# A change to a kernel

A Trainium2 kernel in raw Bass. Each change is traced through the code before it is run; then its result is given, and at the end why.

## The inputs

From the reference program:

~~~python
kernel_name = 'mk_flamingo_gated_d2_seqx_r4_f5c8e8'
~~~

The reference program's inputs, by name, type and shape:

~~~text
x: float32 [4, 512, 256]
ctx_1024: float32 [4, 512, 256]
mask_BxS2_bk1: bool [4, 512]
mask_SxS2_fk1: float32 [512, 512]
g_xattn: float32 [2]
g_ffn: float32 [2]
L0_xattn_relative_bias: float32 [1, 16, 512, 512]
L0_xattn_Wq: float32 [256, 256]
L0_xattn_bq: float32 [256]
L0_xattn_Wk: float32 [256, 256]
L0_xattn_bk: float32 [256]
L0_xattn_Wv: float32 [256, 256]
L0_xattn_bv: float32 [256]
L0_xattn_Wo: float32 [256, 256]
L0_xattn_bo: float32 [256]
L0_ffn_Wp1: float32 [256, 128]
L0_ffn_bp1: float32 [128]
L0_ffn_Wp2: float32 [128, 8]
L0_ffn_bp2: float32 [8]
L0_ffn_W1: float32 [8, 256, 512]
L0_ffn_b1: float32 [8, 512]
L0_ffn_W2: float32 [8, 512, 256]
L0_ffn_b2: float32 [8, 256]
L0_ffn_Wo: float32 [256, 256]
L0_ffn_bo: float32 [256]
L1_xattn_Wq: float32 [256, 256]
L1_xattn_bq: float32 [256]
L1_xattn_Wk: float32 [256, 256]
L1_xattn_bk: float32 [256]
L1_xattn_Wv: float32 [256, 256]
L1_xattn_bv: float32 [256]
L1_xattn_Wo: float32 [256, 256]
L1_xattn_bo: float32 [256]
L1_ffn_gate_w: float32 [8, 256]
L1_ffn_experts_gate_up: float32 [8, 704, 256]
L1_ffn_experts_down: float32 [8, 256, 352]
L1_ffn_shared_gate_w: float32 [704, 256]
L1_ffn_shared_up_w: float32 [704, 256]
L1_ffn_shared_down_w: float32 [256, 704]
L1_ffn_shared_expert_gate_w: float32 [1, 256]
~~~

## The kernel

This version passes the check below. Parts that the changes do not touch are left out, as marked.

~~~python
from contextlib import ExitStack
import concourse.bass as bass
from concourse import mybir
ALU = mybir.AluOpType
ACT = mybir.ActivationFunctionType
F32 = mybir.dt.float32
F32R = mybir.dt.float32r
U32 = mybir.dt.uint32
U8 = mybir.dt.uint8
I32 = mybir.dt.int32
P = 128
HP = P // 2
B, S, D = 4, 512, 256
H, DH = 16, 16
N = B * S
DC = D // P
TT = N // P
QT = S // P
# ... lines 19 to 21 left out
HG = 4
# ... lines 23 to 25 left out
EPS = 1e-5
NEG = -1.0e30
ACT_FIRST, ACT_PLAIN, ACT_EXTRA, EXTRA_HEAD = (0, 2), (0,), (0, 2), 2
MASK_C = -1000000000.0
RUNS = {1: [(0, 0, 2), (2 * DH, 0, 1)], 0: [(0, 0, 1), (DH, 0, 1), (2 * DH, 1, 1)]}
KS = 2 * DH
PARTS = 8
BIAS_SLOTS = HG + 1
STORED = 32 * (4 * B // PARTS)
EARLY = 2
SLOT_TILES = -(-(2 * TT + E1 - 1) // 4) * 4
# ... lines 37 to 45 left out
SHARED_LOADS = [16 * (len(SHARED_COLS[h]) + len(SHARED_ROWS[h])) for h in range(2)]
def chunks(n):
    return [(a, min(P, n - a)) for a in range(0, n, P)]
# ... lines 49 to 78 stand in the diff
    eng.dma_start(at.bias[slot], src[hg * HG + j]).then_inc(at.bias_loaded[slot], 16)
def load_operand(eng, at, dram, per_head_bias, which, hg, b, batches=1):
    dst = at.ks if which else at.qs
    for row, first, count in RUNS[which]:
        row += 1 if per_head_bias and row == KS else 0
        src = dram.qk[which, :, first:first + count, :, b * S:(b + batches) * S].rearrange(
            "(g j h) s d t -> g h (s d) j t", j=HG // 2, h=2)
        for half in range(2):
            rows = slice(half * HP + row, half * HP + row + count * DH)
            eng.dma_start(dst[rows, :, b % 2:b % 2 + batches, :].rearrange("p j b t -> p j (b t)").bitcast(F32),
                          src[hg, half].bitcast(F32)).then_inc(at.qk_loaded[b % 2], 16)
def load_keymask(eng, at, dram, b, batches=1):
    src = dram.keymask[b:b + batches, :].rearrange("b t -> (b t)").unsqueeze(0).unsqueeze(1)
    for half in range(2):
        eng.dma_start(at.ks[half * HP + KS:half * HP + KS + 1, :, b % 2:b % 2 + batches, :].rearrange(
            "p j b t -> p j (b t)").bitcast(F32), src.to_broadcast([1, HG // 2, batches * S]).bitcast(F32)
                      ).then_inc(at.qk_loaded[b % 2], 16)
def load_qk(eng, at, dram, per_head_bias, hg, b):
    for which in range(2):
# ... lines 98 to 161 stand in the diff
            pool.wait_ge(consts, 5)
        @block.tensor
        def _(pe):
# ... lines 165 to 172 stand in the diff
                        last = nc.tensor.matmul(sb.ps[:, 4 + v % 4, i * D:(i + 1) * D],
                                                w.cT[:, c, t * P:(t + 1) * P], w.v[:, c, :],
                                                start=(c == 0), stop=(c == DC - 1))
                last.then_inc(v_done, 1)
# ... lines 177 to 184 stand in the diff
                        if c == 0:
                            pe.wait_ge(norm_done, t + 1)
                        last = nc.tensor.transpose(sb.ps[:, 4 + 2 * (g % 2) + c, i * P:(i + 1) * P],
                                                   sb.tok[:, t, c * P:(c + 1) * P], sb.ident[:, :])
                last.then_inc(turned, 1)
            def project(n):
                which, mo, b = place(n)
                if which == 0:
                    pe.wait_ge(xT_kept, b + 1)
                else:
                    pe.wait_ge(ld.ctx[b], 16)
                if n >= 4:
                    pe.wait_ge(low_done, n - 3)
                src = w.cT if which else sb.xT
                for c in range(DC):
                    last = nc.tensor.matmul(sb.ps[:, n % 4, :], w.qk[:, which, c, mo * P:(mo + 1) * P],
                                            src[:, c, b * S:(b + 1) * S], start=(c == 0), stop=(c == DC - 1))
                last.then_inc(proj_done, 1)
# ... lines 203 to 210 stand in the diff
            pe.wait_ge(q_scaled, 2)
            project(NK)
            project(NK + 1)
            turn(2)
# ... lines 215 to 240 stand in the diff
                                     sb.ps[:, 4 + 2 * (g % 2):6 + 2 * (g % 2), :], ACT.Copy).then_inc(xT_kept, 1)
# ... lines 242 to 332 stand in the diff
    LOADS = 2 * (len(RUNS[0]) + len(RUNS[1])) + (2 if per_head_bias else 0)
    qk_loaded, bias_loaded = at.qk_loaded, at.bias_loaded
    scores_done = sem(tag + "scores_done")
# ... lines 336 to 346 left out
    GROUPS = H // HG
    M = HG * B
    def groups(eng, body):
        for hg in range(GROUPS):
# ... lines 351 to 367 left out
    for place, (n, k) in enumerate(pool_order):
# ... lines 369 to 393 left out
    with nc.Block() as block:
        @block.sync
        def _(sp):
            def zero_slots(hg):
                sp.wait_ge(at.zeros_ready, 2)
                rows = slice(hg * SLOT_TILES // GROUPS, (hg + 1) * SLOT_TILES // GROUPS)
                dst = dram.xs.rearrange("(r p) d -> p r d", p=P)[:, rows, :]
                sp.dma_start(dst[:, :, 0:D], sb.zeros[:, :].unsqueeze(1).to_broadcast([P, SLOT_TILES // GROUPS, D])
                             ).then_inc(zeroed, 16)
                sp.dma_start(dst[:, :, D:DW], sb.spare[:, rows, :].bitcast(F32)).then_inc(zeroed, 16)
            def next_bias(hg, j):
                past = (hg + 1) * HG + j - BIAS_SLOTS
                if past >= 0:
# ... lines 407 to 420 stand in the diff
                if not last:
                    sp.wait_ge(scores_done, (hg * 4 + 4) * 16 + 16)
                    load_qk(sp, at, dram, per_head_bias, hg + 1, 0)
                    for j in range(1, HG if per_head_bias else 0):
                        next_bias(hg, j)
            groups(sp, body)
        @block.tensor
        def _(pe):
            pe.nop().then_inc(scores_done, 32)
            def scores(u):
                for n, k in order[u:u + 2]:
                    hg, b, j = n // M, n % M // HG, n % HG
                    place = tile_place[at_order[n, k]]
# ... lines 434 to 436 left out
                    if place >= 3:
                        pe.wait_ge(*ring[place - 3])
                    rows = slice(j % 2 * HP, j % 2 * HP + KEPT)
                    nc.tensor.matmul(sb.ps[:, ring_bank(place), :],
                                     at.qs[rows, j // 2, b % 2, k * P:(k + 1) * P],
                                     at.ks[rows, j // 2, b % 2, :], start=True, stop=True).then_inc(scores_done, 1)
            def turn(hg, m):
                pe.wait_ge(less_max, act_upto[hg * M + m])
                pe.wait_ge(pool_less_max, pool_upto[hg * M + m])
                for kt in range(QT):
                    if kt % 2 == 0:
                        pe.wait_ge(exp1 if kt else exp0, hg * M + m + 1)
                    for qt in range(QT):
                        for r in range(2):
                            rows, col = slice(r * HP, (r + 1) * HP), (kt % 2 * QT + qt) * HP
# ... lines 452 to 456 left out
            def values(hg, b, kt):
                if kt == 0:
                    pe.wait_ge(exp_first, hg * B + b + 1)
                else:
                    pe.wait_ge(exp1 if kt >= 2 else exp0, hg * M + HG * b + HG + 1)
# ... lines 462 to 471 left out
            def turn_out(hg, b):
                pe.wait_ge(out_kept, hg * B + b + 2)
                place = out_place[hg * B + b]
                pe.wait_ge(*ring[place - 3])
# ... lines 476 to 481 left out
            def body(hg, first, last):
                for m in range(M):
# ... lines 484 to 487 left out
                    early, late = between(hg * M + m)
# ... lines 489 to 502 left out
        def _(dve):
            dve.nop().then_inc(biased, 2)
            dve.nop().then_inc(out_done, 1)
            def add_bias(u):
                n, k = order[u]
                hg, b, j = n // M, n % M // HG, n % HG
                bias = hg * HG + j if per_head_bias else 0
                if per_head_bias and b == 0 and k == 0:
                    dve.wait_ge(bias_loaded[bias % BIAS_SLOTS], (bias // BIAS_SLOTS + 1) * 16)
# ... lines 512 to 514 left out
                nc.vector.tensor_tensor_reduce(
                    at.s[n % 4][:, k, :], sb.ps[:, ring_bank(tile_place[u]), :], at.bias[bias % BIAS_SLOTS][:, k, :],
                    -1.0, 3.0e38, ALU.add, ALU.min, at.nmax[:, n % 4, k:k + 1]).then_inc(biased, 1)
            def turned_out(hg, b):
                return sb.ps[:, ring_bank(out_place[hg * B + b]), :].rearrange("p (t j w) -> p t j w", t=QT, j=HG)
            def invert_sums(hg, b):
                dve.wait_ge(out_turned, hg * B + b + 2)
                dve.wait_ge(out_done, hg * B + b + 1)
                nc.vector.reciprocal(at.rsum[:, :, :], turned_out(hg, b)[:, :, :, DH]).then_inc(sums_ready, 1)
            def normalise(hg, b):
                dve.wait_ge(sums_ready, hg * B + b + 1)
                dst = sb.tok[:, b * QT:(b + 1) * QT, 0:D].rearrange("p t (g f) -> p g t f", g=GROUPS)
                nc.vector.tensor_tensor(
                    dst[:, bass.ds(hg, 1), :, :].rearrange("p g t (j d) -> p (g t) j d", j=HG),
                    turned_out(hg, b)[:, :, :, 0:DH], at.rsum[:, :, :].unsqueeze(3).to_broadcast([P, QT, HG, DH]),
                    ALU.mult).then_inc(out_done, 1)
            for u in range(AHEAD):
                add_bias(u)
            def body(hg, first, last):
                for m in range(M):
                    b, j = m // HG, m % HG
                    u = tiles_issued(hg * M + m)
                    early, late = between(hg * M + m)
# ... lines 538 to 551 left out
        def _(act):
            act.nop().then_inc(exp0, 1)
            act.nop().then_inc(exp1, 1)
            act.nop().then_inc(out_kept, 1)
# ... lines 556 to 561 left out
            def exps(hg, m, half, done):
                act.wait_ge(turned, (hg * M + m) * 2 + half + 1 + 8)
                nc.scalar.activation(at.pT[:, slot(m // HG, m % HG), 2 * half:2 * half + 2, :],
                                     sb.ps[:, 2 + 2 * half:4 + 2 * half, :], ACT.Exp).then_inc(done, 1)
            def exps_by_key_tile(hg, m):
                act.wait_ge(turned, (hg * M + m) * 2 + 1 + 8)
                for kt, done in ((0, exp_first), (1, exp0)):
                    cols = slice(kt * QT * HP, (kt + 1) * QT * HP)
                    nc.scalar.activation(at.pT[:, slot(m // HG, m % HG), 0:2, cols],
                                         sb.ps[:, 2:4, cols], ACT.Exp).then_inc(done, 1)
            def keep_out(hg, b):
                act.wait_ge(av_done, hg * B + b + 1 + 2)
# ... lines 574 to 584 stand in the diff
                        subtract_max(1)
                    if j == HG - 1:
                        exps_by_key_tile(hg, m)
# ... lines 588 to 596 left out
        def _(pool):
            pool.nop().then_inc(turned, 8)
            pool.nop().then_inc(av_done, 2)
            pool.nop().then_inc(out_turned, 1)
            def subtract_max(n, k):
                pool.wait_ge(biased, at_order[n, k] + 1 + 2)
                s = at.s[n % 4][:, k, :]
                nc.gpsimd.tensor_tensor(s, at.nmax[:, n % 4, k:k + 1].to_broadcast([P, S]), s,
                                        ALU.subtract).then_inc(pool_less_max, 1)
            def keep_values(hg, b):
                pool.wait_ge(av_done, hg * B + b + 1)
                src = sb.v[:, b * QT:(b + 1) * QT, :].rearrange("p t (g f) -> p g t f", g=GROUPS)
                nc.gpsimd.tensor_copy(
                    at.vq[:, b % 2, :, :, 0:DH],
                    src[:, bass.ds(hg, 1), :, :].rearrange("p g t (j d) -> p (g t) j d", j=HG)).then_inc(v_ready, 1)
# ... lines 612 to 622 left out
def output_phase(nc, sem, sb, w, tag, args, m):
    tok_turned, tok_kept = sem(tag + "tok_turned"), sem(tag + "tok_kept")
    bias_added, proj_done, added = sem(tag + "bias_added"), sem(tag + "proj_done"), sem(tag + "added")
    stats_done, mv_done, var_ready = sem(tag + "stats_done"), sem(tag + "mv_done"), sem(tag + "var_ready")
    std_ready, rstd_ready = sem(tag + "std_ready"), sem(tag + "rstd_ready")
    norm_done, turned, xT_kept = sem(tag + "norm_done"), sem(tag + "turned"), sem(tag + "xT_kept")
# ... lines 629 to 634 left out
    with nc.Block() as block:
# ... lines 636 to 640 left out
        def _(pe):
# ... lines 642 to 651 left out
            def turn_normed(g):
                pe.wait_ge(norm_done, B * (g + 1))
                if g >= 2:
                    pe.wait_ge(xT_kept, g - 1)
# ... lines 656 to 658 left out
            def project(g):
                pe.wait_ge(tok_kept, g + 1)
                for v in range(2):
# ... lines 662 to 668 left out
                    last.then_inc(proj_done, 1)
            def gate_logits(g):
                pe.wait_ge(xT_kept, g + 1)
# ... lines 672 to 712 left out
        def _(act):
# ... lines 714 to 718 left out
            def root(g):
                act.wait_ge(var_ready, g + 1)
                nc.scalar.activation(sb.std[:, B * g:B * (g + 1)], sb.rstd[:, B * g:B * (g + 1)],
                                     ACT.Sqrt).then_inc(std_ready, 1)
# ... lines 723 to 740 left out
        def _(dve):
            def add(g):
# ... lines 743 to 748 left out
            def statistics(g):
                for b in range(B):
                    if b % 2 == 0:
                        dve.wait_ge(added, 2 * g + b // 2 + 1)
                    nc.vector.bn_stats(sb.stats[:, B * g + b, :], tile_of(sb.x, g)[:, b, :]).then_inc(stats_done, 1)
                for b in range(B):
                    dve.wait_ge(stats_done, B * g + b + 1)
                    nc.vector.bn_aggr(sb.mv[:, B * g + b, :], sb.stats[:, B * g + b, :]).then_inc(mv_done, 1)
                dve.wait_ge(mv_done, B * (g + 1))
                nc.vector.tensor_scalar(sb.rstd[:, B * g:B * (g + 1)], sb.mv[:, B * g:B * (g + 1), 1], EPS, None,
                                        ALU.add).then_inc(var_ready, 1)
            def normalise(g):
                dve.wait_ge(std_ready, g + 1)
                nc.vector.reciprocal(sb.rstd[:, B * g:B * (g + 1)], sb.std[:, B * g:B * (g + 1)]).then_inc(rstd_ready, 1)
                dve.wait_ge(rstd_ready, g + 1)
                dve.wait_ge(tok_turned, g + 1)
                for b in range(B):
                    k = B * g + b
                    nc.vector.tensor_scalar(tile_of(sb.tok, g)[:, b, 0:D], tile_of(sb.x, g)[:, b, :], sb.mv[:, k, 0:1],
                                            sb.rstd[:, k:k + 1], ALU.subtract, ALU.mult).then_inc(norm_done, 1)
# ... lines 769 to 774 left out
def middle_phase(nc, sem, sb, w, at, a, dram, f, ld, stored, cleared, tag):
    turned, kept = sem(tag + "turned"), sem(tag + "kept")
    bias_added, o_done, added = sem(tag + "bias_added"), sem(tag + "o_done"), sem(tag + "added")
    stats_done, mv_done, var_ready = sem(tag + "stats_done"), sem(tag + "mv_done"), sem(tag + "var_ready")
    std_ready, rstd_ready, norm_done = sem(tag + "std_ready"), sem(tag + "rstd_ready"), sem(tag + "norm_done")
# ... lines 780 to 785 left out
    d_done, down_kept, v_copied = sem(tag + "d_done"), sem(tag + "down_kept"), sem(tag + "v_copied")
    hid_scaled, hid_added, consts = sem(tag + "hid_scaled"), sem(tag + "hid_added"), sem(tag + "consts")
    head_done, low_done = sem(tag + "head_done"), sem(tag + "low_done")
# ... lines 789 to 794 left out
        after = [key[2 * b], key[2 * b + 1]] + (query[b - 1] if b else []) + (query[b] if b == B - 1 else [])
# ... lines 796 to 809 left out
    def part_rows(use, part):
        which, b, mo = use
        return dram.qk[1 if which == "k" else 0, mo * H // 2:(mo + 1) * H // 2, part, :, b * S:(b + 1) * S].bitcast(F32)
    def bias_of(use):
        which = 1 if use[0] == "k" else 0
        return w.bqk[:, which, use[2]:use[2] + 1]
    with nc.Block() as block:
        @block.sync
        def _(sp):
# ... lines 819 to 823 left out
            L = "L1_xattn_"
# ... lines 825 to 839 left out
            def store(m):
                sp.wait_ge(low_done, m + 1)
                sp.dma_start(part_rows(cuts[m], 1), sb.parts[:, m % PARTS, 1, :].bitcast(F32)
                             ).then_inc(stored[m % PARTS], 16)
# ... lines 844 to 1041 left out
            def root(k):
                rows = slice(QT * (k % B), QT * (k % B + 1))
                act.wait_ge(var_ready, k + 1)
                nc.scalar.activation(sb.std[:, rows], sb.rstd[:, rows], ACT.Sqrt).then_inc(std_ready, 1)
# ... lines 1046 to 1054 left out
            def head(use):
                m = cuts.index(use)
                act.wait_ge(u_done, u_order.index(use) + 1)
                if m >= PARTS:
                    act.wait_ge(stored[m % PARTS], 32 * (m // PARTS))
                nc.scalar.activation(sb.parts[:, m % PARTS, 0, :], sb.ps[:, u_bank(use), :], ACT.Identity,
                                     bias=bias_of(use)).then_inc(head_done, 1)
                act.wait_ge(head_done, m + 1)
                act.dma_start(part_rows(use, 0), sb.parts[:, m % PARTS, 0, :].bitcast(F32)).then_inc(stored[m % PARTS], 16)
# ... lines 1064 to 1115 left out
            def statistics(k):
                b = k % B
                for i in range(QT):
                    if i % 2 == 0:
                        dve.wait_ge(added, 2 * k + i // 2 + 1)
                    nc.vector.bn_stats(sb.stats[:, QT * b + i, :], sb.x[:, QT * b + i, :]).then_inc(stats_done, 1)
                for i in range(QT):
                    dve.wait_ge(stats_done, QT * k + i + 1)
                    nc.vector.bn_aggr(sb.mv[:, QT * b + i, :], sb.stats[:, QT * b + i, :]).then_inc(mv_done, 1)
                dve.wait_ge(mv_done, QT * (k + 1))
                nc.vector.tensor_scalar(sb.rstd[:, QT * b:QT * (b + 1)], sb.mv[:, QT * b:QT * (b + 1), 1], EPS, None,
                                        ALU.add).then_inc(var_ready, 1)
            def normalise(k):
                b = k % B
                dve.wait_ge(std_ready, k + 1)
                nc.vector.reciprocal(sb.rstd[:, QT * b:QT * (b + 1)], sb.std[:, QT * b:QT * (b + 1)]).then_inc(rstd_ready, 1)
                dve.wait_ge(rstd_ready, k + 1)
                dve.wait_ge(turned, k + 1)
                if k >= B:
                    dve.wait_ge(hid_scaled, 2 * (b + 1))
                for t in range(QT * b, QT * (b + 1)):
                    nc.vector.tensor_scalar(sb.tok[:, t, 0:D], sb.x[:, t, :], sb.mv[:, t, 0:1], sb.rstd[:, t:t + 1],
                                            ALU.subtract, ALU.mult).then_inc(norm_done, 1)
# ... lines 1139 to 1145 left out
            def keep_v(v):
                dve.wait_ge(d_done, d_order.index(("v", v)) + 1)
                nc.vector.tensor_tensor(
                    sb.v[:, 2 * v:2 * v + 2, :], sb.ps[:, d_bank(("v", v)), :].rearrange("p (a d) -> p a d", a=2),
                    w.bv[:, :].unsqueeze(1).to_broadcast([P, 2, D]), ALU.add).then_inc(v_copied, 1)
# ... lines 1151 to 1157 left out
            def cut_parts(use):
                m = cuts.index(use)
                dve.wait_ge(head_done, m + 1)
                if m >= PARTS:
                    dve.wait_ge(stored[m % PARTS], 32 * (m // PARTS))
                nc.vector.scalar_tensor_tensor(sb.parts[:, m % PARTS, 1, :], sb.ps[:, u_bank(use), :], bias_of(use),
                                               sb.parts[:, m % PARTS, 0, :], ALU.add, ALU.subtract).then_inc(low_done, 1)
# ... lines 1165 to 1219 left out
def mixture_phase(nc, sem, sb, m, args, scr, zeroed, out):
# ... lines 1221 to 1234 left out
    xT_kept = sem("xT_kept")
# ... lines 1236 to 1266 left out
    with nc.Block() as block:
# ... lines 1268 to 1518 left out
        def _(dve):
# ... lines 1520 to 1594 left out
            def shared_product(half, b, i):
                k, g, rows = shared_tile(half, b, i), half * B + b, shared_rows(half, i)
# ... lines 1597 to 1613 left out
            def expert_add(b):
                dve.wait_ge(x_added, b * QT + QT)
                dve.wait_ge(y_summed, b + 1)
                rows = slice(QT * b, QT * (b + 1))
# ... lines 1618 to 1627 left out
            def prod(it, u):
                dve.wait_ge(silu_done, it * 4 + (u + 1))
                dve.wait_ge(h_turned, it * 4 + (u + 1))
                nc.vector.tensor_tensor(m.hs[:, u % 2, 0:I1], m.gs[:, u % 2, :], sb.ps[:, 2 * (u % 2) + 1, 0:I1],
                                        ALU.mult).then_inc(prod_done, 1)
            def keep_y(it, u):
                dve.wait_ge(down_done, it * 4 + (u + 1 + 2))
                dve.wait_ge(id_kept, it * 4 + (u + 1 + 4))
                nc.vector.tensor_scalar(m.y[:, u, :], sb.ps[:, 6 + u % 2, 0:D], m.id[:, u, 1:2].bitcast(F32), None,
                                        ALU.mult).then_inc(y_kept, 1)
# ... lines 1638 to 1659 left out
def build(nc, a, out):
    ctx = ExitStack()
    with ctx:
        names = [0]
        layer_sems, used = [ctx.enter_context(ExitStack())], []
        def sem(name):
            used.append(layer_sems[0].enter_context(nc.semaphore(name)))
            return used[-1]
        def buffers(stack):
            def made(name, shape, dt):
                names[0] += 1
                return stack.enter_context(nc.sbuf_tensor(f"{name}_{names[0]}", shape, dt))
            return made
        def dram(name, shape, dt):
            return nc.dram_tensor(name, shape, dt, kind="Internal").ap()
        sb, buf = Names(), buffers(ctx)
        sb.x = buf("x", [P, TT, D], F32)
        sb.tok = buf("tok", [P, TT, DW], F32)
        sb.xT = buf("xT", [P, DC, N], F32)
        sb.ident = buf("ident", [P, P], F32)
        sb.stats = buf("stats", [P, TT, 6], F32)
        sb.mv = buf("mv", [P, TT, 2], F32)
        sb.std = buf("std", [P, TT], F32)
        sb.rstd = buf("rstd", [P, TT], F32)
        sb.gates = buf("gates", [P, 4], F32)
        sb.rawg = buf("rawg", [P, 4], F32)
        sb.gate03 = buf("gate03", [P, 1], F32)
        sb.warm = buf("warm", [P, 2], F32)
        sb.zeros = buf("zeros", [P, D], F32)
        sb.spare = buf("spare", [P, SLOT_TILES, DW - D], I32)
        sb.ps = ctx.enter_context(nc.psum_tensor("ps", [P, 8, 512], F32))
        aw = Names()
        aw.o = buf("o", [P, DC, D], F32)
        aw.bo = buf("bo", [P, D], F32)
        scratch = Names()
        scratch.keymask = dram("keymask_scratch", [B, S], F32R)
        scratch.xs = dram("slots_in", [SLOT_TILES * P, DW], F32)
        scratch.ys = dram("slots_out", [2 * N + SLOT_TILES * P, D], F32)
        scratch.qk = [dram(f"qk_scratch{i}", [2, H, 2, DH, N], F32R) for i in range(2)]
        def input_loads(layer):
            ld, made = Names(), lambda name: ctx.enter_context(nc.semaphore(f"L{layer}_{name}_loaded"))
            ld.k, ld.bk, ld.v, ld.q, ld.o, ld.mask, ld.gates = [made(s) for s in ("k", "bk", "v", "q", "o", "mask", "gates")]
            ld.x, ld.ctx = [made(f"x{b}") for b in range(B)], [made(f"ctx{b}") for b in range(B)]
            return ld
        def attention_buffers(layer, at, made):
            sb.v = made("v", [P, TT, D], F32)
            bias = made("bias", [P, HG if layer == 0 else 1, QT, S], F32)
            at.bias = [bias[:, i, :, :] for i in range(HG if layer == 0 else 1)]
# ... lines 1708 to 1725 stand in the diff
                at.qk_loaded = [sem(f"qk_loaded{i}") for i in range(2)]
            at.bias_loaded = [sem(f"bias_loaded{j}") for j in range(BIAS_SLOTS if layer == 0 else 0)]
# ... lines 1728 to 1737 stand in the diff
                at.pT = buf("pT", [P, 2 * HG - 1, QT, S], F32)
# ... lines 1739 to 1753 stand in the diff
                if layer == 0:
                    f, buf = Names(), buffers(fm)
                    f.wp1 = buf("wp1", [P, DC, NAV], F32)
# ... lines 1757 to 1774 left out
                    next_dr.qk = scratch.qk[1]
                    stored = [ctx.enter_context(nc.semaphore(f"L1_stored{i}")) for i in range(PARTS)]
                    at.qk_loaded = [ctx.enter_context(nc.semaphore(f"L1_qk_loaded{i}")) for i in range(2)]
                    at.zeros_ready = ctx.enter_context(nc.semaphore("zeros_ready"))
                    first_layer, cleared = layer_sems[0], list(used)
# ... lines 1780 to 1786 stand in the diff
                    m.lgT = buf("lgT", [P, S], F32)
                    m.lg = buf("lg", [P, TT, E1 + 1], F32)
                    m.top = buf("top", [P, TT, 8], F32)
                    m.e = buf("e", [P, TT, E1], F32)
                    m.sum = buf("sum", [P, TT], F32)
                    m.rsum = buf("rsum", [P, TT], F32)
# ... lines 1793 to 1831 left out
                    output_phase(nc, sem, sb, aw, "o1_", a, m)
# ... lines 1833 to 1835 left out
    for half in range(2):
# ... lines 1837 to 1839 left out
    for place, h, src, n in SHARED_COLS[half]:
# ... lines 1841 to 1888 left out
~~~

## The check

Each version is built for the chip and then run in the instruction-level simulator with its race detector on. The run must end, and the outputs must be finite and agree with the reference within bounds. A version can fail by a data race, a semaphore race, a deadlock, NaN or inf, wrong values, a read of memory that it has not written, or a refusal by the build. The simulator fills memory that was never written with NaN and refuses most reads of bytes that still belong to an earlier tile. The race detector takes semaphore waits and drains, with what follows from them, as order. Queue order serves between TensorE's matmuls and transposes, except in the row-tile case below; on another engine it does not order a compute instruction's write after an earlier compute instruction's read, whatever the distance. It also counts as data races, when nothing orders them, two engines on one PSUM bank and 32-partition quadrant, reads included; two matmuls from different row tiles of one tiling mode into one bank and quadrant; and two Pool instructions in which different Q7 cores both read or both write the same 16 partitions, the cores being counted from each operand's start partition. A wait on an engine's compute instruction covers its earlier compute instructions. Most reads of SBUF or PSUM bytes last written under another tensor's name are refused, padding included.

## Change 1, to the kernel above

~~~diff
--- before.py
+++ after.py
@@ -49,30 +49,25 @@
 def load_context(eng, w, a, ld, b):
     eng.dma_start(w.cT[:, :, b * S:(b + 1) * S],
                   a["ctxT"].rearrange("(c p) n -> p c n", p=P)[:, :, b * S:(b + 1) * S]).then_inc(ld.ctx[b], 16)
-def load_rest(eng, sb, w, at, a, layer, ld):
-    L = f"L{layer}_xattn_"
+def load_rest(eng, sb, w, a, ld):
+    L = "L0_xattn_"
+    def load_x(b):
+        eng.dma_start(sb.x[:, QT * b:QT * (b + 1), :], a["x"][b].rearrange("(p t) d -> p t d", p=P)
+                      ).then_inc(ld.x[b], 16)
     eng.dma_start(w.qk[:, 1, :, :], a[L + "Wk"].rearrange("(c p) n -> p c n", p=P)).then_inc(ld.k, 16)
-    if layer == 0:
-        eng.dma_start(sb.rawg[:, 0:2], a["g_xattn"].partition_broadcast(P)).then_inc(ld.gates, 16)
-        eng.dma_start(sb.rawg[:, 2:4], a["g_ffn"].partition_broadcast(P)).then_inc(ld.gates, 16)
-        for b in range(B):
-            eng.dma_start(sb.x[:, QT * b:QT * (b + 1), :], a["x"][b].rearrange("(p t) d -> p t d", p=P)
-                          ).then_inc(ld.x[b], 16)
-            if b == 0:
-                load_context(eng, w, a, ld, 2)
+    load_x(0)
+    load_context(eng, w, a, ld, 2)
+    for b in range(1, B):
+        load_x(b)
+    eng.dma_start(w.bqk[:, 0, :], a[L + "bq"]).then_inc(ld.q, 16)
+    eng.dma_start(w.qk[:, 0, :, :], a[L + "Wq"].rearrange("(c p) n -> p c n", p=P)).then_inc(ld.q, 16)
+    eng.dma_start(w.m8[:, :], a["keymask"]).then_inc(ld.mask, 16)
     eng.dma_start(w.v[:, :, :], a[L + "Wv"].rearrange("(c p) n -> p c n", p=P)).then_inc(ld.v, 16)
     eng.dma_start(w.bv[:, :], a[L + "bv"].partition_broadcast(P)).then_inc(ld.v, 16)
-    if layer == 0:
-        eng.dma_start(w.m8[:, :], a["keymask"]).then_inc(ld.mask, 16)
-    eng.dma_start(w.bqk[:, 0, :], a[L + "bq"]).then_inc(ld.q, 16)
-    eng.dma_start(w.qk[:, 0, :, :], a[L + "Wq"].rearrange("(c p) n -> p c n", p=P)).then_inc(ld.q, 16)
+    eng.dma_start(sb.rawg[:, 0:2], a["g_xattn"].partition_broadcast(P)).then_inc(ld.gates, 16)
+    eng.dma_start(sb.rawg[:, 2:4], a["g_ffn"].partition_broadcast(P)).then_inc(ld.gates, 16)
     eng.dma_start(w.bo[:, :], a[L + "bo"].partition_broadcast(P)).then_inc(ld.o, 16)
     eng.dma_start(w.o[:, :, :], a[L + "Wo"].rearrange("(c p) n -> p c n", p=P)).then_inc(ld.o, 16)
-    if layer == 0:
-        for j in range(2):
-            load_bias(eng, at, a["bias"], 0, j)
-    else:
-        eng.dma_start(at.bias[0], a["mask"].rearrange("(p t) k -> p t k", p=P)).then_inc(ld.mask, 16)
 def load_bias(eng, at, bias_dram, hg, j):
     slot = (hg * HG + j) % BIAS_SLOTS
     src = bias_dram.rearrange("h (p t) k -> h p t k", p=P)
@@ -98,64 +93,73 @@
         load_operand(eng, at, dram, per_head_bias, which, hg, b)
     if per_head_bias:
         load_keymask(eng, at, dram, b)
-def projection_phase(nc, sem, sb, w, at, a, dram, layer, ld, tag):
+def projection_phase(nc, sem, sb, w, at, a, dram, ld, tag):
     mask_kept, mask_stored = sem(tag + "mask_kept"), sem(tag + "mask_stored")
     consts, gates_ready, q_scaled = sem(tag + "consts"), sem(tag + "gates_ready"), sem(tag + "q_scaled")
     stats_done, mv_done, var_ready = sem(tag + "stats_done"), sem(tag + "mv_done"), sem(tag + "var_ready")
     std_ready, rstd_ready = sem(tag + "std_ready"), sem(tag + "rstd_ready")
     norm_done, turned, xT_kept = sem(tag + "norm_done"), sem(tag + "turned"), sem(tag + "xT_kept")
-    proj_done, head_done = sem(tag + "proj_done"), sem(tag + "head_done")
-    low_done = sem(tag + "low_done")
-    stored = [sem(tag + f"stored{i}") for i in range(PARTS)]
+    proj_done, head_done, low_done = sem(tag + "proj_done"), sem(tag + "head_done"), sem(tag + "low_done")
+    v_done, v_copied = sem(tag + "v_done"), sem(tag + "v_copied")
     NK = DC * B
-    at.stored, at.loaded_ahead, at.joint_load = stored, 2, True
-    v_done, v_copied = sem(tag + "v_done"), sem(tag + "v_copied")
     NT = 2 * NK
     NV = TT // 2
+    KEY_EARLY, KEY_LATE, QUERY_EARLY, QUERY_LATE = (0, 1), (2, 3), (4, 5), (6, 7)
+    home = {g: i for i, g in enumerate(KEY_EARLY + QUERY_EARLY + KEY_LATE + QUERY_LATE[:1])}
+    LAST, FIRST = QUERY_LATE[-1], KEY_EARLY[0]
+    home[LAST] = home[FIRST]
+    stored = [sem(tag + f"stored{g}") for g in range(NT // 2)]
+    at.loaded_ahead, at.joint_load = 2, True
+    at.stored_early = [(stored[g], 32) for g in KEY_EARLY + QUERY_EARLY]
+    at.stored_late = [(stored[g], 32) for g in KEY_LATE + QUERY_LATE]
     def place(n):
-        if n < NK:
-            return 1, n % DC, n // DC
-        return 0, n % NK // B, n % B
-    def part_rows(n, part):
-        which, mo, b = place(n)
-        return dram.qk[which, mo * H // 2:(mo + 1) * H // 2, part, :, b * S:(b + 1) * S].bitcast(F32)
+        return 1 if n < NK else 0, n % NK // B, n % B
+    def part(n, i):
+        return sb.parts[:, home[n // 2], i, n % 2, :]
+    def store(eng, g, i):
+        which, mo, b = place(2 * g)
+        rows = dram.qk[which, mo * H // 2:(mo + 1) * H // 2, i, :, b * S:(b + 2) * S]
+        eng.dma_start(rows.bitcast(F32), sb.parts[:, home[g], i, :, :].rearrange("p b t -> p (b t)").bitcast(F32)
+                      ).then_inc(stored[g], 16)
     with nc.Block() as block:
         @block.sync
         def _(sp):
-            if layer == 0:
-                load_rest(sp, sb, w, at, a, layer, ld)
-                sp.wait_ge(mask_kept, 1)
-                sp.dma_start(dram.keymask.bitcast(F32), w.mf[:, :].bitcast(F32)).then_inc(mask_stored, 16)
-            for n in range(NT):
-                if n == NK:
-                    sp.wait_ge(mask_stored, 16)
-                    load_keymask(sp, at, dram, 0, 2)
-                    for b in range(2):
-                        sp.wait_ge(stored[DC * b], 32)
-                    load_operand(sp, at, dram, True, 1, 0, 0, 2)
-                if n == NK + B:
-                    sp.wait_ge(consts, 3)
-                    for b in range(2):
-                        sp.wait_ge(stored[(NK + b) % PARTS], 32 * ((NK + b) // PARTS + 1))
-                    load_operand(sp, at, dram, True, 0, 0, 0, 2)
-                sp.wait_ge(low_done, n + 1)
-                sp.dma_start(part_rows(n, 1), sb.parts[:, n % PARTS, 1, :].bitcast(F32)).then_inc(stored[n % PARTS], 16)
+            load_rest(sp, sb, w, a, ld)
+            def store_low(g):
+                sp.wait_ge(low_done, 2 * g + 2)
+                store(sp, g, 1)
+            store_low(0)
+            store_low(1)
+            sp.wait_ge(mask_kept, 1)
+            sp.dma_start(dram.keymask.bitcast(F32), w.mf[:, :].bitcast(F32)).then_inc(mask_stored, 16)
+            sp.wait_ge(mask_stored, 16)
+            load_keymask(sp, at, dram, 0, 2)
+            sp.wait_ge(stored[0], 32)
+            load_operand(sp, at, dram, True, 1, 0, 0, 2)
+            sp.wait_ge(consts, 3)
+            store_low(4)
+            sp.wait_ge(stored[4], 32)
+            load_operand(sp, at, dram, True, 0, 0, 0, 2)
+            for j in range(2):
+                load_bias(sp, at, a["bias"], 0, j)
+            store_low(5)
+            for j in range(2, HG):
+                load_bias(sp, at, a["bias"], 0, j)
+            for g in KEY_LATE + QUERY_LATE:
+                store_low(g)
             sp.wait_ge(ld.o, 32)
         @block.gpsimd
         def _(pool):
-            if layer == 0:
-                nc.gpsimd.memset(sb.ident[:, :], 0.0).then_inc(consts, 1)
-                pool.wait_ge(consts, 1)
-                nc.gpsimd.affine_select(out=sb.ident[:, :], in_=sb.ident[:, :], compare_op=ALU.not_equal, fill=1.0,
-                                        base=0, pattern=[[-1, P]], channel_multiplier=1).then_inc(consts, 1)
-                pool.wait_ge(consts, 2)
-                for half in range(2):
-                    ones = at.qs[half * HP + KS:half * HP + KS + 1, :, :, :]
-                    fill = nc.gpsimd.memset(ones.bitcast(F32), 1.0)
-                fill.then_inc(consts, 1)
-                pool.wait_ge(consts, 3)
-            else:
-                pool.nop().then_inc(consts, 3)
+            nc.gpsimd.memset(sb.ident[:, :], 0.0).then_inc(consts, 1)
+            pool.wait_ge(consts, 1)
+            nc.gpsimd.affine_select(out=sb.ident[:, :], in_=sb.ident[:, :], compare_op=ALU.not_equal, fill=1.0,
+                                    base=0, pattern=[[-1, P]], channel_multiplier=1).then_inc(consts, 1)
+            pool.wait_ge(consts, 2)
+            for half in range(2):
+                ones = at.qs[half * HP + KS:half * HP + KS + 1, :, :, :]
+                fill = nc.gpsimd.memset(ones.bitcast(F32), 1.0)
+            fill.then_inc(consts, 1)
+            pool.wait_ge(consts, 3)
             nc.gpsimd.memset(at.vq[:, :, :, :, :], 0.0).then_inc(consts, 1)
             pool.wait_ge(consts, 4)
             nc.gpsimd.memset(at.vq[:, :, :, :, DH:DH + 1], 1.0).then_inc(consts, 1)
@@ -165,8 +169,9 @@
             def project_v(v):
                 if v == 0:
                     pe.wait_ge(ld.v, 32)
-                if v >= NV // 2:
-                    pe.wait_ge(xT_kept, 3 + (v - NV // 2) // 2)
+                    pe.wait_ge(xT_kept, B)
+                if v >= 4:
+                    pe.wait_ge(v_copied, v - 3)
                 for i in range(2):
                     t = 2 * v + i
                     for c in range(DC):
@@ -177,8 +182,6 @@
             def turn(g):
                 if g >= 2:
                     pe.wait_ge(xT_kept, g - 1)
-                else:
-                    pe.wait_ge(v_copied, 2 * g + 2)
                 for c in range(DC):
                     for i in range(QT):
                         t = QT * g + i
@@ -203,8 +206,6 @@
             pe.wait_ge(ld.k, 16)
             for n in range(NK):
                 project(n)
-            for v in range(NV // 2):
-                project_v(v)
             pe.wait_ge(consts, 2)
             turn(0)
             turn(1)
@@ -215,26 +216,30 @@
             turn(3)
             for n in range(NK + 2, NT):
                 project(n)
-            for v in range(NV // 2, NV):
+            for v in range(NV):
                 project_v(v)
         @block.scalar
         def _(act):
-            if layer == 0:
-                load_context(act, w, a, ld, 0)
-                act.dma_start(w.bqk[:, 1, :], a["L0_xattn_bk"]).then_inc(ld.bk, 16)
-                load_context(act, w, a, ld, 1)
-                load_context(act, w, a, ld, 3)
-                act.wait_ge(consts, 2)
+            load_context(act, w, a, ld, 0)
+            act.dma_start(w.bqk[:, 1, :], a["L0_xattn_bk"]).then_inc(ld.bk, 16)
+            load_context(act, w, a, ld, 1)
+            load_context(act, w, a, ld, 3)
+            act.wait_ge(consts, 2)
             nc.scalar.activation(sb.warm[:, 0:1], sb.ident[:, 0:1], ACT.Sqrt)
             def head(n):
                 which, mo, b = place(n)
                 act.wait_ge(proj_done, n + 1)
-                if n >= PARTS:
-                    act.wait_ge(stored[n % PARTS], 32 * (n // PARTS))
-                nc.scalar.activation(sb.parts[:, n % PARTS, 0, :], sb.ps[:, n % 4, :], ACT.Identity,
+                if n == 2 * LAST:
+                    act.wait_ge(stored[FIRST], 32)
+                nc.scalar.activation(part(n, 0), sb.ps[:, n % 4, :], ACT.Identity,
                                      bias=w.bqk[:, which, mo:mo + 1]).then_inc(head_done, 1)
-                act.wait_ge(head_done, n + 1)
-                act.dma_start(part_rows(n, 0), sb.parts[:, n % PARTS, 0, :].bitcast(F32)).then_inc(stored[n % PARTS], 16)
+            def store_head(g):
+                act.wait_ge(head_done, 2 * g + 2)
+                store(act, g, 0)
+            def root(i):
+                rows = slice(i * TT // 2, (i + 1) * TT // 2)
+                act.wait_ge(var_ready, i + 1)
+                nc.scalar.activation(sb.std[:, rows], sb.rstd[:, rows], ACT.Sqrt).then_inc(std_ready, 1)
             def keep_x(g):
                 act.wait_ge(turned, g + 1)
                 nc.scalar.activation(sb.xT[:, :, g * S:(g + 1) * S],
@@ -242,91 +247,99 @@
             act.wait_ge(ld.bk, 16)
             for n in range(4):
                 head(n)
-            act.wait_ge(ld.gates, 32)
-            nc.scalar.activation(sb.gates[:, :], sb.rawg[:, :], ACT.Tanh).then_inc(gates_ready, 1)
-            nc.scalar.activation(sb.warm[:, 0:1], sb.ident[:, 0:1], ACT.Sqrt)
-            act.wait_ge(var_ready, 1)
-            nc.scalar.activation(sb.std[:, :], sb.rstd[:, :], ACT.Sqrt).then_inc(std_ready, 1)
-            for n in range(4, NK):
+                if n % 2:
+                    store_head(n // 2)
+            root(0)
+            head(4)
+            root(1)
+            for n in range(5, NK):
                 head(n)
-            for j in range(2, HG):
-                load_bias(act, at, a["bias"], 0, j)
             keep_x(0)
             keep_x(1)
             head(NK)
             head(NK + 1)
+            store_head(4)
             keep_x(2)
             keep_x(3)
-            for n in range(NK + 2, NT):
-                head(n)
+            head(NK + 2)
+            head(NK + 3)
+            store_head(5)
+            for g in KEY_LATE:
+                store_head(g)
+            for g in QUERY_LATE:
+                head(2 * g)
+                head(2 * g + 1)
+                store_head(g)
+            act.wait_ge(ld.gates, 32)
+            nc.scalar.activation(sb.gates[:, :], sb.rawg[:, :], ACT.Tanh).then_inc(gates_ready, 1)
             nc.scalar.activation(sb.warm[:, 1:2], sb.ident[:, 0:1], ACT.Exp)
         @block.vector
         def _(dve):
             def cut_parts(n):
                 which, mo, b = place(n)
                 dve.wait_ge(head_done, n + 1)
-                if n >= PARTS:
-                    dve.wait_ge(stored[n % PARTS], 32 * (n // PARTS))
-                nc.vector.scalar_tensor_tensor(sb.parts[:, n % PARTS, 1, :], sb.ps[:, n % 4, :], w.bqk[:, which, mo:mo + 1],
-                                               sb.parts[:, n % PARTS, 0, :], ALU.add, ALU.subtract).then_inc(low_done, 1)
+                if n == 2 * LAST:
+                    dve.wait_ge(stored[FIRST], 32)
+                nc.vector.scalar_tensor_tensor(part(n, 1), sb.ps[:, n % 4, :], w.bqk[:, which, mo:mo + 1],
+                                               part(n, 0), ALU.add, ALU.subtract).then_inc(low_done, 1)
             def keep_v(v):
                 dve.wait_ge(v_done, v + 1)
                 nc.vector.tensor_tensor(
                     sb.v[:, 2 * v:2 * v + 2, :], sb.ps[:, 4 + v % 4, :].rearrange("p (a d) -> p a d", a=2),
                     w.bv[:, :].unsqueeze(1).to_broadcast([P, 2, D]), ALU.add).then_inc(v_copied, 1)
             def statistics(b):
-                if layer == 0:
-                    dve.wait_ge(ld.x[b], 16)
+                dve.wait_ge(ld.x[b], 16)
                 for t in range(QT * b, QT * b + QT):
                     nc.vector.bn_stats(sb.stats[:, t, :], sb.x[:, t, :]).then_inc(stats_done, 1)
+            def variance(i):
+                rows = slice(i * TT // 2, (i + 1) * TT // 2)
+                for t in range(rows.start, rows.stop):
+                    dve.wait_ge(stats_done, t + 1)
+                    nc.vector.bn_aggr(sb.mv[:, t, :], sb.stats[:, t, :]).then_inc(mv_done, 1)
+                dve.wait_ge(mv_done, rows.stop)
+                nc.vector.tensor_scalar(sb.rstd[:, rows], sb.mv[:, rows, 1], EPS, None, ALU.add).then_inc(var_ready, 1)
+            def invert(i):
+                rows = slice(i * TT // 2, (i + 1) * TT // 2)
+                dve.wait_ge(std_ready, i + 1)
+                nc.vector.reciprocal(sb.rstd[:, rows], sb.std[:, rows]).then_inc(rstd_ready, 1)
             def normalise(b):
+                dve.wait_ge(rstd_ready, b // 2 + 1)
                 for t in range(QT * b, QT * b + QT):
                     nc.vector.tensor_scalar(sb.tok[:, t, 0:D], sb.x[:, t, :], sb.mv[:, t, 0:1], sb.rstd[:, t:t + 1],
                                             ALU.subtract, ALU.mult).then_inc(norm_done, 1)
-            late = 0 if layer == 0 else 2
-            for b in range(B):
-                if b >= late:
-                    cut_parts(b - late)
-                statistics(b)
-            for n in range(B - late, 4):
-                cut_parts(n)
-            for t in range(TT):
-                dve.wait_ge(stats_done, t + 1)
-                nc.vector.bn_aggr(sb.mv[:, t, :], sb.stats[:, t, :]).then_inc(mv_done, 1)
-            dve.wait_ge(mv_done, TT)
-            nc.vector.tensor_scalar(sb.rstd[:, :], sb.mv[:, :, 1], EPS, None, ALU.add).then_inc(var_ready, 1)
-            if layer == 0:
-                dve.wait_ge(ld.mask, 16)
-                nc.vector.tensor_scalar(w.mf[:, :], w.m8[:, :].bitcast(U8), 1.0, -NEG, ALU.subtract, ALU.mult).then_inc(mask_kept, 1)
-                dve.wait_ge(gates_ready, 1)
-                nc.vector.tensor_scalar(sb.gate03[:, :], sb.gates[:, 2:3], 0.3, None, ALU.mult)
+            cut_parts(0)
+            statistics(0)
+            cut_parts(1)
+            statistics(1)
+            variance(0)
+            cut_parts(2)
+            cut_parts(3)
+            statistics(2)
+            invert(0)
+            cut_parts(4)
+            normalise(0)
+            statistics(3)
+            variance(1)
+            cut_parts(5)
+            normalise(1)
+            cut_parts(6)
+            cut_parts(7)
             dve.wait_ge(ld.q, 32)
             nc.vector.tensor_scalar(w.bqk[:, 0, :], w.bqk[:, 0, :], SCALE, None, ALU.mult).then_inc(q_scaled, 1)
             nc.vector.tensor_scalar(w.qk[:, 0, :, :], w.qk[:, 0, :, :], SCALE, None, ALU.mult).then_inc(q_scaled, 1)
-            dve.wait_ge(std_ready, 1)
-            nc.vector.reciprocal(sb.rstd[:, :], sb.std[:, :]).then_inc(rstd_ready, 1)
-            dve.wait_ge(rstd_ready, 1)
-            normalise(0)
-            keep_v(0)
-            keep_v(1)
-            normalise(1)
-            keep_v(2)
-            keep_v(3)
-            cut_parts(4)
-            cut_parts(5)
+            invert(1)
             normalise(2)
             normalise(3)
-            cut_parts(6)
-            cut_parts(7)
+            dve.wait_ge(ld.mask, 16)
+            nc.vector.tensor_scalar(w.mf[:, :], w.m8[:, :].bitcast(U8), 1.0, -NEG, ALU.subtract, ALU.mult).then_inc(mask_kept, 1)
             for n in range(NK, NT):
                 cut_parts(n)
-            if layer == 1:
-                dve.wait_ge(ld.mask, 16)
-                nc.vector.tensor_scalar(at.bias[0], at.bias[0], MASK_C, None, ALU.mult)
+            for v in range(NV):
+                keep_v(v)
+            dve.wait_ge(gates_ready, 1)
+            nc.vector.tensor_scalar(sb.gate03[:, :], sb.gates[:, 2:3], 0.3, None, ALU.mult)
             dve.wait_ge(ld.o, 32)
-            nc.vector.tensor_scalar(w.bo[:, :], w.bo[:, :], sb.gates[:, layer:layer + 1], None, ALU.mult)
-            for v in range(NV // 2, NV):
-                keep_v(v)
+            nc.vector.tensor_scalar(w.bo[:, :], w.bo[:, :], sb.gates[:, 0:1], None, ALU.mult)
 def attention_phase(nc, sem, sb, at, dram, bias_dram, zeroed, tag):
     per_head_bias = bias_dram is not None
     KEPT = 3 * DH + 1 if per_head_bias else 3 * DH
@@ -407,14 +420,16 @@
                     sp.wait_ge(biased, at_order[past // HG * M + M - HG + past % HG, QT - 1] + 1 + 2)
                 load_bias(sp, at, bias_dram, hg + 1, j)
             def body(hg, first, last):
-                if per_head_bias and first:
-                    next_bias(hg, 0)
                 for b in range(at.loaded_ahead if first else 1, B):
                     sp.wait_ge(scores_done, (hg * 4 + b) * 16 + 16)
-                    for i in range(PARTS) if first and b == 2 else ():
-                        sp.wait_ge(at.stored[i], STORED)
+                    for stored in at.stored_early if first and b == 2 else ():
+                        sp.wait_ge(*stored)
                     load_qk(sp, at, dram, per_head_bias, hg, b)
                     if per_head_bias and b == 1 and not (first or last):
+                        next_bias(hg, 0)
+                    for stored in at.stored_late if first and b == 2 else ():
+                        sp.wait_ge(*stored)
+                    if per_head_bias and first and b == 2:
                         next_bias(hg, 0)
                     if zeroed is not None and b == 2:
                         zero_slots(hg)
@@ -574,11 +589,13 @@
                 act.wait_ge(out_turned, hg * B + b + 1)
                 nc.scalar.activation(at.oT[:, :], sb.ps[:, 6, :], ACT.Copy).then_inc(out_kept, 1)
             subtract_max(0)
-            for i in range(PARTS):
-                act.wait_ge(at.stored[i], STORED)
+            for stored in at.stored_early:
+                act.wait_ge(*stored)
             def body(hg, first, last):
                 for m in range(M):
                     b, j = m // HG, m % HG
+                    for stored in at.stored_late if first and m == HG else ():
+                        act.wait_ge(*stored)
                     if j == 3 and not (first and b == 0):
                         keep_out(*before(hg, b))
                     if first and m == 0:
@@ -1708,18 +1725,21 @@
             at.qs = made("qs", [P, HG // 2, 2, S], F32R)
             at.ks = made("ks", [P, HG // 2, 2, S], F32R)
             at.vq = made("vq", [P, 2, QT, HG, VW], F32)
-        def projection_buffers(made):
+        def projection_buffers(layer, made):
             aw.qk = made("qk", [P, 2, DC, D], F32)
             aw.v = made("v", [P, DC, D], F32)
             aw.bqk = made("bqk", [P, 2, DC], F32)
             aw.bv = made("bv", [P, D], F32)
             aw.cT = made("cT", [P, DC, N], F32)
-            sb.parts = made("parts", [P, PARTS, 2, S], F32R)
-            aw.m8 = made("m8", [B, S // 4], U32)
-            aw.mf = made("mf", [B, S], F32R)
+            if layer == 0:
+                aw.m8 = made("m8", [B, S // 4], U32)
+                aw.mf = made("mf", [B, S], F32R)
+                sb.parts = made("parts", [P, DC * B - 1, 2, 2, S], F32R)
+            else:
+                sb.parts = made("parts", [P, PARTS, 2, S], F32R)
         mem, pm, at = ExitStack(), ExitStack(), Names()
         attention_buffers(0, at, buffers(mem))
-        projection_buffers(buffers(pm))
+        projection_buffers(0, buffers(pm))
         ld = input_loads(0)
         for layer in range(2):
             if layer == 0:
@@ -1728,10 +1748,12 @@
             dr = Names()
             dr.qk, dr.keymask, dr.xs = scratch.qk[layer], scratch.keymask, scratch.xs
             if layer == 0:
-                projection_phase(nc, sem, sb, aw, at, a, dr, layer, ld, "p0_")
+                projection_phase(nc, sem, sb, aw, at, a, dr, ld, "p0_")
             pm.close()
             with ExitStack() as am:
                 buf = buffers(am)
+                at.nmax = buf("nmax", [P, 4, QT], F32)
+                at.rsum = buf("rsum", [P, QT, HG], F32)
                 s01 = buf("s", [P, 2, QT, S], F32)
                 at.s = [s01[:, i, :, :] for i in range(2)] + [
                     sb.xT[:, i, :].rearrange("p (t k) -> p t k", t=QT) for i in range(2)]
@@ -1739,15 +1761,13 @@
                 at.oT = buf("oT", [P, S], F32)
                 if layer == 0:
                     at.bias.append(buf("bias_more", [P, QT, S], F32)[:, :, :])
-                at.nmax = buf("nmax", [P, 4, QT], F32)
-                at.rsum = buf("rsum", [P, QT, HG], F32)
                 zeroed = sem("zeroed") if layer == 1 else None
                 attention_phase(nc, sem, sb, at, dr, a["bias"] if layer == 0 else None, zeroed, f"a{layer}_")
             mem.close()
             if layer == 0:
                 mem, pm = ExitStack(), ExitStack()
                 attention_buffers(1, at, buffers(mem))
-                projection_buffers(buffers(pm))
+                projection_buffers(1, buffers(pm))
                 ld = input_loads(1)
             aw.gate = sb.gates[:, layer:layer + 1]
             with ExitStack() as fm:
@@ -1780,7 +1800,8 @@
                     layer_sems[0] = ctx.enter_context(ExitStack())
                     middle_phase(nc, sem, sb, aw, at, a, next_dr, f, ld, stored, cleared, "m_")
                     first_layer.close()
-                    at.stored, at.loaded_ahead, at.joint_load = stored, 2, False
+                    at.stored_early, at.stored_late = [(done, STORED) for done in stored], []
+                    at.loaded_ahead, at.joint_load = 2, False
                 else:
                     m, buf = Names(), buffers(fm)
                     m.gw = buf("gw", [P, DC, GW], F32)
~~~

### Trace

1. Hunks in order.
- `load_rest` is layer 0 only: loads reordered, bias loads moved out.
- `projection_phase`: groups of two batches, `home`, one `stored[g]` per group, `stored_early`/`stored_late`, `place(n)` renumbered, SP order rewritten.
- Pool: layer-1 branch dropped.
- PE: `project_v` now follows all projections, on banks 4 to 7.
- ACT: `head`/`store_head`/`root` split. DVE: `variance`/`invert` halves, `keep_v` at the end.
- Attention SP: first `next_bias(hg, 0)` moves to b == 2, waits split early/late. Attention ACT: early wait before the loop, late wait at `m == HG`.
- Buffers: `parts` becomes [P, 7, 2, 2, S] in layer 0; `m8`/`mf` are layer 0 only; `nmax`/`rsum` are allocated before `s`.
- Middle phase: `stored_early` holds all eight semaphores.

2. Does `parts` still fit? It is 7*2*2*512*4 = 57344 bytes. The projection buffers are qk 4096, v 2048, bqk 16, bv 1024, cT 16384, m8 512, mf 2048, parts 57344: 83472 in all. The attention buffers at the same stack position are nmax 64, rsum 64, s 16384, pT 57344, oT 2048, bias_more 8192: 84096, unchanged in total and already built by the passing kernel. 83472 is below that, so space holds.

3. Group indexing. `place(n)`: n=0 gives (1,0,0), n=7 gives (1,1,3), n=8 gives (0,0,0), n=15 gives (0,1,3). Group g covers n=2g and 2g+1, one `mo`, batches b and b+1. Hence `dram.qk[..., b * S:(b + 2) * S]` matches `parts[:, home, i, 0:2, :]`. Head group 0 uses heads 0 to 3, thus mo 0; batches 0 and 1 need groups 0 and 4. SP waits `stored[0], 32` and `stored[4], 32` before those loads. The b == 2 load needs groups 1 and 5, in `stored_early`. Groups with mo 1 are read from hg 2 on, after SP's late wait.

4. PE banks. `project(n)` uses bank n%4 and waits `low_done, n - 3`; cuts run 0 to 15 in order. `turn(0)` and `turn(1)` use banks 4 to 7 with nothing earlier there, so dropping their `v_copied` wait is sound. `project_v(0)` waits `xT_kept, B`, so ACT's reads of banks 4 to 7 are over; v=4 waits `v_copied, 1`, v=7 waits 4. Closed.

5. Does any engine cycle exist? ACT: heads 0 to 3, `root(0)`, head 4, `root(1)`, heads 5 to 7. DVE: cut 0, stats 0, cut 1, stats 1, `variance(0)`, cuts 2 and 3, stats 2, `invert(0)`, cut 4, normalise 0, stats 3, `variance(1)`, cut 5. `invert(0)` needs `root(0)`, which needs only `variance(0)`. `root(1)` follows head 4, and `variance(1)` needs only cut 4 before it. Cut 5 needs head 5, after `root(1)`. SP's `low_done, 4` and later 10 are reached without SP, apart from its early loads. `head(14)` waits `stored[0], 32`, fed by both stores of group 0 long before. `gates_ready` comes after head 15, and DVE waits on it after its cuts and `keep_v`. No cycle.

6. Statistics halves. `variance(1)` waits `stats_done` 9 to 16 and `mv_done, 16`; `normalise(2)` waits `rstd_ready, 2`. `invert(i)` overwrites `rstd` after `std_ready`, so ACT's read is finished. Ordered.

7. Slot reuse inside the phase. `home` is 0→0, 1→1, 4→2, 5→3, 2→4, 3→5, 6→6, and `home[7] = home[0] = 0`. Group 7 overwrites slot 0 after ACT and DVE each wait `stored[FIRST], 32`. Sound here, but it leaves the last store reading slot 0.

8. The `parts` bytes then go to attention. Offsets from the common base, as plain sums of the sizes: parts starts at about 26128, so slot 0 is about 26128–34320, slots 1 to 3 run to about 58896, slot 4 to about 67088, slot 5 to about 75280, slot 6 to about 83472. Attention: nmax and rsum 0–128, s 128–16512, pT 16512–73856, oT 73856–75904, bias_more 75904–84096. `nmax` and `s` fall on weights and cT, whose readers are compute engines of the closed block. `bias_more` falls past slot 5 and is loaded after SP's late waits. Both close.

9. Is pT protected for m = 0 to 3? ACT waits only `stored_early` (groups 0, 1, 4, 5), then runs the exps, and takes `stored_late` at `m == HG` (4). pT slots of 8192 bytes: 0 is 16512–24704, 1 to 32896, 2 to 41088, 3 to 49280, 4 to 57472, 5 to 65664, 6 to 73856. Late bytes are slot 0 of parts (group 7, about 26128–34320) and about 58896–83472 (groups 2, 3, 6). Those touch pT slots 1, 2, 5 and 6; only 0, 3 and 4 are clear. `slot()` is left out, but four heads of batch 0 need four distinct pT slots and only three are clear. With the plain mapping 0 to 3, heads 1 and 2 overwrite group 7's bytes.

10. Does anything else order group 7's stores before those exps? `store_head(7)` is issued by ACT and `store_low(7)` by SP at the end; each increments `stored[7]`. The printed waits on it are SP's at b == 2 and ACT's at m == 4. The exps of m 0 to 3 depend on `turned`, scores, the subtracted max and qk loads of groups 0 and 4, none of which follows `stored[7]`. SP's last projection wait is on `ld.o`. ACT having issued the DMA does not end it: the Trainium skill's DMA page has the completion semaphore, at its full count, as the author's ordering. A block end could serve only if it waited for DMAs; no printed line does that. The removed code waited on every `stored[i]` before the loop, which covered this.

11. Middle phase: `(done, STORED)` with 64 for all eight keeps the old counts; the late list is empty. Fine.

12. Ranking: the one fault found is ACT's exp writes into pT over `parts` slot 0 while the last query group's stores may still read it. It is unordered on every schedule, although time would often hide it. The forecast is a data race, with residual doubt over the unseen `slot()` and block exit.

Verdict before the run: it fails with a data race (chance of passing: 21 in 100).

### Result

The version failed with a data race.

~~~text
RaceCondition: Single-core race (core 0)
WRITE(pT_33) without proper synchronization with prior op READ(parts_29) that updates p0_stored7 to 16, but this WRITE only waited on p0_stored7 >= 0. The prior op is SDMA packets on HWDGE queue of Activation (qActDynamicHW) engines 0,1,2,3,4,5,6,7 (#11 on engine 0).
Prior Instruction I-343 : ACT DMACopy wait:S[p0_head_done]>=16 out=[dt.float32@qk_scratch0_set+525312:[[65536, 8], [2048, 16], [1, 1024]]] in=[dt.float32@parts_29_set:[[14336, 128], [1, 1], [1, 1024]]] queue=qActDynamicHW mode=Copy oob_is_err=True cce_op=AluOpType.bypass single_packet=False ant_dge_precooked=False  update:S[p0_stored7]+=16
Current Instruction I-4700 : ACT Activation wait:S[a0_turned]>=11 out=[dt.float32@pT_33_set+2048:[[14336, 128], [1, 1024]]] in=[dt.float32@ps_set+1024:[[4096, 128], [1, 1024]], 0, 1, 0] func=ActivationFunctionType.Exp  update:S[a0_exp0]++1
~~~

## Trying a fix

Step 9 found it. The `parts_29` read is ACT's store of group 7, `p0_stored7`; `a0_turned` >= 11 marks m = 1, half 0, and `pT_33` +2048 is pT slot 1, at 24704. The late list must precede that `exps`, so its wait moves to `m == 1`.

~~~diff
--- before.py
+++ after.py
@@ -595,5 +595,5 @@
                 for m in range(M):
                     b, j = m // HG, m % HG
-                    for stored in at.stored_late if first and m == HG else ():
+                    for stored in at.stored_late if first and m == 1 else ():
                         act.wait_ge(*stored)
                     if j == 3 and not (first and b == 0):
~~~

All four late stores are complete before ACT writes pT for m = 1, whatever slots the unseen `slot()` gives heads 1 to 3. Head 0 still runs early; its slot 0 likely ends at 24704, below `parts` at about 26128. No store depends on attention, so no cycle arises, and no count or size changes. The residual risk is an exp issued ahead in left-out lines or another race hidden behind this one. Chance of passing: 84 in 100.

The patched version passed the check.

The patched version passed, not run on a chip: with the late list awaited at `m == 1`, the check finds nothing else. The patch cures the fault but over-orders: by step 9's bounds, groups 2, 3 and 6 miss `pT` slots 1 to 4. So "the late list must precede that `exps`" is too strong: for the reported write only `stored[7]` must. The exps of m = 1 to 3 now wait for every late store, which `m == HG` let them overlap. A different entry for group 7 in `home` is another possible repair. "All four late stores" is false: four groups, eight stores. The slots of heads 0, 2 and 3 rest on the left-out `slot()`.

## Why change 1 failed

The rule is the one that the Trainium skill's DMA page gives: a DMA that has been issued may still be reading its source, and its completion semaphore at the full count says that it has ended. Issuing it from ACT gives no order to ACT's later writes. Before the change, ACT waited on every `at.stored[i]` at `STORED` ahead of the loop, so no exp could meet a store.

On a chip the hazard is real. Probably time hides it (not run); otherwise `qk_scratch` receives exponentials.

The trace in hindsight. The forecast of the trace was right, by the true cause. Steps 9 and 10 decided it, and both hold. Step 9 rested in part on the left-out `slot()`; the message settles that for m = 1, which writes at element 2048, slot 1. The slots of heads 0, 2 and 3 stay unseen. The patched version does not depend on those of heads 2 and 3; it does need head 0's slot to be clear of the late stores, and its run reported no race there. The message also settles the doubt about the block exit: the checker takes no order for this DMA from it. It names only the store issued by ACT; whether SP's low-half store of group 7 races likewise was not run alone, and the patched version waits for both.

To carry over. When one wait over all stores is split into early and late sets, map each late store's source bytes onto the buffers allocated over them, and check that nothing written before the late wait touches those bytes unless something else orders it after the store's completion, above all where two groups share a slot.
